# A change to a kernel

A Trainium2 kernel in raw Bass. Each change is traced through the code before it is run; then its result is given, and at the end why.

## The inputs

From the reference program:

~~~python
kernel_name = 'mk_sandwich_d1_jaxref_r8_0d89ff'
~~~

The reference program's inputs, by name, type and shape:

~~~text
L0_attn_x: float32 [16, 256, 128]
L0_attn_w_qkv: float32 [128, 384]
L0_attn_w_out: float32 [128, 128]
L0_attn_b_out: float32 [128]
L0_ffn_ln1_w: float32 [2, 128]
L0_ffn_ln1_b: float32 [2, 128]
L0_ffn_ln2_w: float32 [2, 128]
L0_ffn_ln2_b: float32 [2, 128]
L0_ffn_wq: float32 [2, 128, 128]
L0_ffn_wk: float32 [2, 128, 128]
L0_ffn_wv: float32 [2, 128, 128]
L0_ffn_wo: float32 [2, 128, 128]
L0_ffn_bq: float32 [2, 128]
L0_ffn_bk: float32 [2, 128]
L0_ffn_bv: float32 [2, 128]
L0_ffn_bo: float32 [2, 128]
L0_ffn_gate_w: float32 [2, 128, 8]
L0_ffn_gate_b: float32 [2, 8]
L0_ffn_e_w1: float32 [2, 8, 128, 512]
L0_ffn_e_b1: float32 [2, 8, 512]
L0_ffn_e_w2: float32 [2, 8, 512, 128]
L0_ffn_e_b2: float32 [2, 8, 128]
~~~

## The kernel

This version passes the check below. Parts that the changes do not touch are left out, as marked.

~~~python
from contextlib import ExitStack
import numpy as np
import concourse.bass as bass
from concourse import mybir
ALU = mybir.AluOpType
ACT = mybir.ActivationFunctionType
AX = mybir.AxisListType
F32 = mybir.dt.float32
BF16 = mybir.dt.bfloat16
I32 = mybir.dt.int32
U32 = mybir.dt.uint32
P = 128
H = 16
HD = P // H
HG = 4
NG = H // HG
E = 8
TOP = 2
EPS = 1e-5
SCALE = float(HD) ** -0.5
MASKED = -1e30
TERM = [(0, 0), (0, 1), (0, 2), (1, 0), (1, 1), (2, 0)]
TERMS = len(TERM)
ROWS = TERMS * HD
SHIFT = P - 2
NPRE, NRSTD, NRES, NSPLIT = 4, 4, 14, 3
STACK_DMAS = TERMS
NTOP, NPLACE = 6, 7
def need(eng, sem, value):
    if isinstance(value, int) and value <= 0:
        return
    eng.wait_ge(sem, value)
def build(nc, x_in, w_qk, w_v, w_o, b_qk, b_v, b_o, ln1, ln2, gate_w, gate_b, e_w1, e_b1, e_w2, e_b2, out):
    B, T, D = x_in.shape
    assert D == P and T == 2 * P and B % 2 == 0 and B >= 10
    L, _, _, DFF = e_w1.shape
    FC = DFF // P
    NT = B * 2
    MAXJ = B
    JOBS = TOP * B + E
    REG = (MAXJ + 1) * T
    pe, act, dve, pool, sp = nc.tensor, nc.scalar, nc.vector, nc.gpsimd, nc.sync
    with ExitStack() as ctx:
        def sb(name, shape, dt=F32):
            return ctx.enter_context(nc.sbuf_tensor(name, shape, dt))
        def sem(name):
            return ctx.enter_context(nc.semaphore(name))
        bank = [ctx.enter_context(nc.psum_tensor(f"bank{i}", [P, 512], F32)) for i in range(8)]
# ... lines 49 to 51 left out
        rank_bank, sum_bank = post_bank[:, T + 4 * E:T + 6 * E], post_bank[:, T + 6 * E:T + 7 * E]
        x_all = sb("x_all", [P, NT, P])
        f_all = sb("f_all", [P, NT, P])
        hT_all = sb("hT_all", [P, NT * P])
# ... lines 56 to 73 left out
        iota_e = sb("iota_e", [P, E])
        pre_st = sb("pre_st", [P, 2, 6])
        pre_mv = sb("pre_mv", [P, 2, 2, 2])
        pre_r = sb("pre_r", [P, 2, 2])
# ... lines 78 to 96 left out
        post_r = sb("post_r", [P, 2, 2])
        st2 = sb("st2", [P, 2, 6])
        mv2 = sb("mv2", [P, 2, 2, 2])
        r2 = sb("r2", [P, 2, 2])
# ... lines 101 to 113 left out
        before = sb("before", [P, P], BF16)
# ... lines 115 to 145 left out
        x_routed = nc.dram_tensor("x_routed", [E * REG + T, P], F32, kind="Internal").ap()
        y_routed = nc.dram_tensor("y_routed", [JOBS * T, P], F32, kind="Internal").ap()
# ... lines 148 to 151 left out
        expert_ld = [sem("expert_ld0"), sem("expert_ld1")]
        pre_stats, pre_rstd, xn_ok = sem("pre_stats"), sem("pre_rstd"), sem("xn_ok")
        xT_ps, xT_sb, qk_ps, v_ps = sem("xT_ps"), sem("xT_sb"), sem("qk_ps"), sem("v_ps")
        qkf_sb, split, v_sb = sem("qkf_sb"), sem("split"), sem("v_sb")
# ... lines 156 to 160 left out
        o1_ps, attn_n, o2_ps, onT_sb, o3_ps = sem("o1_ps"), sem("attn_n"), sem("o2_ps"), sem("onT_sb"), sem("o3_ps")
        res, post_rstd = sem("res"), sem("post_rstd")
        hT_ps, hT_sb, lg_ps, lg_sb = sem("hT_ps"), sem("hT_sb"), sem("lg_ps"), sem("lg_sb")
        gate_v, gate_a, gate_p = sem("gate_v"), sem("gate_a"), sem("gate_p")
# ... lines 165 to 176 left out
        SMALL = 12 * 16
# ... lines 178 to 180 left out
            def __init__(self, v, par, phase):
                self.v, self.par, self.phase = v, par, phase
                self.b = v - phase * B
        def item(step, d):
            n, par, phase, lo, hi = step
            if isinstance(n, int):
                v = n + d
                return Item(v, v % 2, v // B) if lo <= v < hi else None
            return Item(n + d, (par + d) % 2, phase)
        def step_phase(step):
            n, par, phase, lo, hi = step
            return 2 if lo == 2 * B else 1
        def group(step, k, lag):
            d, g = divmod(k - lag, NG)
            return item(step, d), g
        def run_steps(eng, slot, lo, hi):
            def peeled(a, b):
                for n in range(a, b):
                    for k in range(NG):
                        slot((n, n % 2, None, lo, hi), k)
            at = lo - (3 if hi == 3 * B else 2)
            for phase in range(lo // B, hi // B):
                first, last = phase * B + (6 if phase == 1 else 4), phase * B + B - (4 if phase == 2 else 2)
                peeled(at, first)
                with eng.Fori(first, last - 1, 2) as n:
                    for d in range(2):
                        for k in range(NG):
# ... lines 208 to 210 left out
        def alone(eng):
            eng.sem_inc(waited, 1)
        def unit(i, g, u):
            return 12 * i.v + 3 * g + u + 1
        def stack_ready(i):
            return 8 * STACK_DMAS * (i.v + (2 if i.par == 0 else 1))
        def rows_ready(i, g):
            return 32 * i.v + 16 * (g // 2 + 1)
# ... lines 219 to 257 left out
        def pe_values(i, g, half):
            G = 4 * i.v + g
# ... lines 260 to 272 left out
        def pe_max_T(i, g):
            G = 4 * i.v + g
            pe.wait_ge(negmax, 2 * G + 2)
            need(pe, mT_sb, G)
            o = mid_bank[0:2 * HG, 0:P].bitcast(BF16)
            for qb in range(2):
                m = nc.tensor.transpose(o[:, qb * P:(qb + 1) * P],
                                        mparts[:, g % 2, qb].rearrange("p a h -> p (a h)"), identb[:])
            m.then_inc(maxT_ps, 1)
        def pe_xT(i):
            pe.wait_ge(xn_ok, 2 * i.v + 2)
            need(pe, qkf_sb, 4 * i.v)
            for j in range(2):
                m = nc.tensor.transpose(pre_bank[:, j * P:(j + 1) * P], xn[:, i.par, j], ident[:])
            m.then_inc(xT_ps, 1)
        def pe_qk(i):
            pe.wait_ge(xT_sb, i.v + 1)
            if i.v - 4 >= B if isinstance(i.v, int) else i.phase > 0:
                pe.wait_ge(hT_sb, i.v - 4 - B + 1)
            for t in range(2):
                m = nc.tensor.matmul(pre_bank[:, t * T:(t + 1) * T], wqk_s[:, i.phase, t], xT[:, i.par],
                                     start=True, stop=True)
            m.then_inc(qk_ps, 1)
        def pe_v(i):
            for j in range(2):
                m = nc.tensor.matmul(v_bank[:, j * P:(j + 1) * P], xT[:, i.par, j * P:(j + 1) * P],
                                     wv_s[:, i.phase], start=True, stop=True)
            m.then_inc(v_ps, 1)
        def pe_o1(i, qb):
            if qb == 0:
                pe.wait_ge(ot_sb, 4 * i.v + 4)
                need(pe, res, NRES * (i.v - 1) + 1)
            else:
                pe.wait_ge(attn_n, 4 * i.v + 2)
            for g in range(NG):
                m = nc.tensor.transpose(post_bank[:, g * P:(g + 1) * P], oT[:, i.par, g, qb * P:(qb + 1) * P],
                                        ident[:])
            m.then_inc(o1_ps, 1)
        def pe_o2(i):
            pe.wait_ge(attn_n, 4 * i.v + 4)
            for qb in range(2):
                m = nc.tensor.transpose(post_bank[:, qb * P:(qb + 1) * P], on[:, i.par, qb], ident[:])
            m.then_inc(o2_ps, 1)
        def pe_o3(i):
            pe.wait_ge(onT_sb, i.v + 1)
            for qb in range(2):
                m = nc.tensor.matmul(post_bank[:, qb * P:(qb + 1) * P], onT[:, i.par, qb * P:(qb + 1) * P],
                                     wo_s[:, i.phase], start=True, stop=True)
            m.then_inc(o3_ps, 1)
        def pe_hT(i):
            pe.wait_ge(res, NRES * i.v + NRES)
            end = (2 if i.v < 2 * B else 3) * B if isinstance(i.v, int) else None
            pe.wait_ge(qkf_sb, 4 * (min(i.v + 4, end) if end else i.v + 4))
            for j in range(2):
                m = nc.tensor.transpose(pre_bank[:, T + j * P:T + (j + 1) * P], hn[:, i.par, j], ident[:])
            m.then_inc(hT_ps, 1)
        def pe_logits(i):
            pe.wait_ge(hT_sb, i.v - B + 1)
            need(pe, lg_sb, i.v - B)
            for j in range(2):
                m = nc.tensor.matmul(lg_bank[:, j * E:(j + 1) * E], hT[:, i.par, j * P:(j + 1) * P],
                                     gw_s[:, 0], start=True, stop=True)
            m.then_inc(lg_ps, 1)
        def pe_rank(i):
            u = i.v - B
            pe.wait_ge(placed, NPLACE * u + 2)
            a = either[:].rearrange("p t e -> p (t e)")
            nc.tensor.matmul(rank_bank, before[:], a, start=True, stop=False, skip_group_check=True)
            nc.tensor.matmul(rank_bank[:, E:2 * E], onesb[:], either[:, 0], start=False, stop=True,
                             skip_group_check=True)
            nc.tensor.matmul(sum_bank, onesb[:], either[:, 0], start=True, stop=False, skip_group_check=True)
            nc.tensor.matmul(sum_bank, onesb[:], either[:, 1], start=False, stop=True,
                             skip_group_check=True).then_inc(rank_ps, 1)
        def pe_slot(step, k):
            first = item(step, -4)
            cur, nxt, nxt2, old, older, oldest = (item(step, d) for d in (0, 1, 2, -1, -2, -3))
            (ie, ge), (iv, gv), (im, gm) = group(step, k, 2), group(step, k, 3), group(step, k, 1)
            if cur:
                pe_max(cur, k, 0)
            if ie:
                pe_scores(ie, ge, 0)
            if k == 0 and nxt:
                pe_qk(nxt)
            if k == 3 and old:
                if nxt:
                    pe.wait_ge(v_sb, nxt.v + 1)
                if oldest and oldest.phase == 1:
                    pe.wait_ge(lg_sb, oldest.v - B + 1)
                if first and first.phase == 1:
                    pe.wait_ge(placed, NPLACE * (first.v - B) + 4)
                pe_o1(old, 0)
            if im:
                pe_max_T(im, gm)
            if cur:
                pe_max(cur, k, 1)
            if ie:
                pe_scores(ie, ge, 1)
# ... lines 370 to 373 left out
            if k == 3 and older and older.phase > 0:
                pe_hT(older)
            if cur:
                pe_max(cur, k, 2)
            if ie:
                pe_scores(ie, ge, 2)
            if iv:
                pe_values(iv, gv, 1)
            if k == 0 and older:
                pe_o3(older)
            if k == 1 and older and (nxt or oldest and oldest.phase == 1):
                pe.wait_ge(res, NRES * older.v + 1)
            if k == 1 and oldest and oldest.phase == 1:
                pe_logits(oldest)
            if k == 1 and first and first.phase == 1:
                pe_rank(first)
            if k == 1 and nxt:
                pe_v(nxt)
            if k == 3 and older and older.phase > 0 and nxt2:
                pe.wait_ge(hT_sb, older.v - B + 1)
            if k == 3 and nxt2:
                pe_xT(nxt2)
            if k == 3 and old:
                pe_o1(old, 1)
        def act_exp(i, g, u):
            act.wait_ge(sT_ps, unit(i, g, u))
            if u == 0:
                need(act, pv_ps, 4 * i.v + g - 1)
            bk = exp_bank[(g + u) % 2]
            if u == 0:
                o, s = prob1[:, g % 2].rearrange("p h q -> p (h q)"), bk[:]
            else:
                o, s = prob0[:, g % 2, 2 * u - 2:2 * u].rearrange("p h q -> p (h q)"), bk[:]
            nc.scalar.activation(o, s, ACT.Exp, scale=SCALE).then_inc(exp_done, 1)
        def act_oT(i, g):
            act.wait_ge(pv_ps, 4 * i.v + g + 1)
            if g == 0:
                need(act, o1_ps, 2 * (i.v - 2) + 2)
            nc.scalar.copy(oT[:, i.par, g], pv_bank[:, 0:T]).then_inc(ot_sb, 1)
        def act_qk(i, t):
            if t == 0:
                act.wait_ge(qk_ps, i.v + 1)
                need(act, split, NSPLIT * (i.v - 1) + 1)
                need(act, stack_dma[i.par], stack_ready(i) - 16 * STACK_DMAS)
            for o in (qkf[:, t], parts[:, i.par, t, 0]):
                nc.scalar.activation(o, pre_bank[:, t * T:(t + 1) * T], ACT.Identity,
                                     bias=bqk_s[:, i.phase, t:t + 1]).then_inc(qkf_sb, 1)
        def act_part(i):
            act.wait_ge(split, NSPLIT * i.v + 1)
            nc.scalar.copy(parts[:, i.par, :, 1], rest[:]).then_inc(split, 1)
        def act_slot(step, k):
            cur, nxt, nxt2, old, older = (item(step, d) for d in (0, 1, 2, -1, -2))
            (ie, ge), (io, go) = group(step, k, 2), group(step, k, 4)
            if io:
# ... lines 428 to 452 left out
            if k == 0 and nxt:
                act_qk(nxt, 1)
            if k == 3 and nxt2:
                act.wait_ge(xT_ps, nxt2.v + 1)
                need(act, v_ps, nxt2.v - 1)
                nc.scalar.activation(xT[:, nxt2.par], pre_bank[:, 0:T], ACT.Identity,
                                     scale=ln1_s[:, nxt2.phase, 0:1], bias=ln1_s[:, nxt2.phase, 1:2])\
                  .then_inc(xT_sb, 1)
        def dve_reduce(i, g, u):
            dve.wait_ge(max_ps, unit(i, g, u))
            if u == 0:
                need(dve, negmax, 2 * (4 * i.v + g) - 2)
            bk = max_bank[(g + u) % 2]
            if u == 0:
                o, s = negm[:, g % 2, 0], bk[:].rearrange("p (h k) -> p h k", h=HG)
            else:
                o, s = negm[:, g % 2, 1, 2 * u - 2:2 * u], bk[:].rearrange("p (h k) -> p h k", h=2)
            nc.vector.tensor_reduce(o, s, AX.X, ALU.max, negate=True).then_inc(max_done, 1)
        def dve_split_max(i, g):
            G = 4 * i.v + g
            dve.wait_ge(max_done, unit(i, g, 2))
            need(dve, maxT_ps, G - 1)
            nc.vector.tensor_copy(mparts[:, g % 2, :, 0], negm[:, g % 2]).then_inc(negmax, 1)
            dve.wait_ge(negmax, 2 * G + 1)
            nc.vector.tensor_tensor(mparts[:, g % 2, :, 1], negm[:, g % 2], mparts[:, g % 2, :, 0],
                                    ALU.subtract).then_inc(negmax, 1)
        def dve_mT(i, g):
            dve.wait_ge(maxT_ps, 4 * i.v + g + 1)
            need(dve, row_dma[g % 2], rows_ready(i, g) - 16)
            nc.vector.tensor_copy(mT[:, g % 2], mid_bank[0:2 * HG, 0:P].bitcast(BF16)).then_inc(mT_sb, 1)
        def dve_norm(i, qb):
            dve.wait_ge(o1_ps, 2 * i.v + qb + 1)
            o = post_bank[:].rearrange("p (h c) -> p h c", c=32)
            need(dve, o2_ps, i.v - 1)
            nc.vector.reciprocal(rden[:, qb], o[:, :, HD]).then_inc(attn_n, 1)
            dve.wait_ge(attn_n, 4 * i.v + 2 * qb + 1)
            nc.vector.tensor_tensor(on[:, i.par, qb].rearrange("p (h d) -> p h d", d=HD), o[:, :, 0:HD],
                                    rden[:, qb].unsqueeze(2).to_broadcast([P, H, HD]),
                                    ALU.mult).then_inc(attn_n, 1)
        def dve_stats(src, st, s, base):
            need(dve, s, base)
            alone(dve)
            for j in range(2):
                nc.vector.bn_stats(st[:, j], src[j]).then_inc(s, 1)
        def dve_moments(st, mv, s, base):
            dve.wait_ge(s, base + 2)
            alone(dve)
            for j in range(2):
                nc.vector.bn_aggr(mv[:, j], st[:, j]).then_inc(s, 1)
        def tiles(t, i):
            return [t[:, bass.ds(2 * i.b + j, 1), :].rearrange("p a d -> p (a d)") for j in range(2)]
        def pair(t, i):
            return t[:, bass.ds(2 * i.b, 2), :]
        def dve_normal(dst, src, mv, r, s, last=1):
            for j in range(2):
                nc.vector.tensor_scalar(dst[j], src[j], mv[:, j, 0:1], r[:, j:j + 1],
                                        ALU.subtract, ALU.mult).then_inc(s, last if j else 1)
        def dve_residual(i):
            base = NRES * i.v
            dve.wait_ge(o3_ps, i.v + 1)
            nc.vector.tensor_tensor(att[:, i.par], post_bank[:, 0:T].rearrange("p (j d) -> p j d", j=2),
                                    bo_s[:, i.phase:i.phase + 1].to_broadcast([P, 2, P]),
                                    ALU.add).then_inc(res, 1)
            if i.phase > 0:
                dve.wait_ge(res, base + 1)
                nc.vector.tensor_tensor(pair(f_all, i), pair(f_all, i), att[:, i.par], ALU.add).then_inc(res, 1)
        def summed(i):
            return NRES * i.v + (2 if i.phase > 0 else 1)
        def dve_residual_stats(i):
            src = tiles(f_all, i) if i.phase > 0 else [att[:, i.par, j] for j in range(2)]
            dve_stats(src, post_st, res, summed(i))
        def dve_residual_moments(i):
            need(dve, post_rstd, NRSTD * (i.v - 2) + 2)
            dve_moments(post_st, post_mv[:, i.par], res, summed(i))
        def dve_normalise(i):
            dve.wait_ge(post_rstd, NRSTD * i.v + (2 if i.phase == 0 else NRSTD))
            if i.phase > 0:
                need(dve, hT_ps, i.v - B - 1)
                if i.phase == 1:
                    need(dve, hk_sb, i.v - B - 1)
                dve_normal([hn[:, i.par, j] for j in range(2)], tiles(f_all, i), post_mv[:, i.par],
                           post_r[:, i.par], res, NRES - 7)
            else:
                att_j = [att[:, i.par, j] for j in range(2)]
                dve_normal(att_j, att_j, post_mv[:, i.par], post_r[:, i.par], res)
        def dve_x(i):
            dve.wait_ge(res, NRES * i.v + 7)
            nc.vector.tensor_tensor(pair(x_all, i), pair(x_all, i), att[:, i.par], ALU.add).then_inc(res, 1)
        def dve_f(i):
            dve.wait_ge(post_rstd, NRSTD * i.v + NRSTD)
            dve_normal(tiles(f_all, i), tiles(x_all, i), mv2[:, i.par], r2[:, i.par], res)
        def dve_values(i):
            dve.wait_ge(v_ps, i.v + 1)
            need(dve, pv_ps, 4 * (i.v - 2) + 4)
            for j in range(2):
                m = nc.vector.tensor_tensor(vaug[:, i.par, j, :, 0:HD],
                                            v_bank[:, j * P:(j + 1) * P].rearrange("p (h d) -> p h d", h=H),
                                            bv_s[:, i.phase].rearrange("p (h d) -> p h d", h=H), ALU.add)
            m.then_inc(v_sb, 1)
        def dve_logits(i):
            dve.wait_ge(lg_ps, i.v - B + 1)
            need(dve, top, NTOP * (i.v - B))
            nc.vector.tensor_tensor(lgt[:], lg_bank.rearrange("p (j e) -> p j e", j=2),
                                    gb_s[:, 0:1].to_broadcast([P, 2, E]), ALU.add).then_inc(lg_sb, 1)
        def dve_top(i, piece):
            u = i.v - B
            at = NTOP * u
            if piece == 0:
                dve.wait_ge(lg_sb, u + 1)
                need(dve, top, at)
                alone(dve)
                for j in range(2):
                    nc.vector.max(out=mx[:, j], in_=lgt[:, j]).then_inc(top, 1)
            elif piece == 1:
                dve.wait_ge(top, at + 2)
                alone(dve)
                for j in range(2):
                    nc.vector.max_index(out=mi[:, j], in_max=mx[:, j], in_values=lgt[:, j]).then_inc(top, 1)
                gap = gap_all[:, bass.ds(2 * i.b, 2)]
                nc.vector.tensor_tensor(gap, mx[:, :, 1], mx[:, :, 0], ALU.subtract).then_inc(top, 1)
            else:
                dve.wait_ge(top, at + 4)
                alone(dve)
                nc.vector.tensor_copy(expert_all[:, bass.ds(2 * i.b, 2)], mi[:, :, 0:TOP]).then_inc(top, 1)
        def dve_place(i, piece):
            u = i.v - B
            at = NPLACE * u
            expert = expert_all[:, bass.ds(2 * i.b, 2)]
            place = place_all[:, bass.ds(2 * i.b, 2)]
            if piece == 0:
                dve.wait_ge(top, NTOP * u + NTOP)
                need(dve, placed, at)
                alone(dve)
                nc.vector.tensor_tensor(onehot[:].rearrange("p t r e -> p (t r) e"),
                                        expert.rearrange("p t r -> p (t r)").unsqueeze(2)
                                        .to_broadcast([P, 2 * TOP, E]),
                                        iota_e[:].unsqueeze(1).to_broadcast([P, 2 * TOP, E]),
                                        ALU.is_equal).then_inc(placed, 1)
            elif piece == 1:
                dve.wait_ge(placed, at + 1)
                need(dve, rank_ps, u)
                nc.vector.tensor_tensor(either[:], onehot[:, :, 0], onehot[:, :, 1], ALU.add).then_inc(placed, 1)
            elif piece == 2:
                dve.wait_ge(rank_ps, u + 1)
                nc.vector.tensor_tensor(places[:], rank_bank.rearrange("p (t e) -> p t e", t=2),
                                        counts[:].unsqueeze(1).to_broadcast([P, 2, E]), ALU.add)\
                  .then_inc(placed, 1)
                dve.wait_ge(placed, at + 3)
                nc.vector.tensor_tensor(counts[:], sum_bank, counts[:], ALU.add).then_inc(placed, 1)
            elif piece == 3:
                dve.wait_ge(placed, at + 4)
                for t in range(2):
                    m = nc.vector.tensor_tensor(picked[:, t], onehot[:, t],
                                                places[:, t:t + 1].to_broadcast([P, TOP, E]), ALU.mult)
                m.then_inc(placed, 1)
            elif piece == 4:
                dve.wait_ge(placed, at + 5)
                nc.vector.tensor_reduce(place, picked[:], AX.X, ALU.add).then_inc(placed, 1)
            else:
                dve.wait_ge(placed, at + 6)
                need(dve, x_sent[i.par], sent(i) - 16 * 2 * TOP)
                nc.vector.scalar_tensor_tensor(out=x_at[:, i.par], in0=expert, scalar=float(REG), in1=place,
                                               op0=ALU.mult, op1=ALU.add).then_inc(placed, 1)
        def sent(i):
            return 8 * 2 * TOP * (i.v - B + (2 if i.par == 0 else 1))
        def dve_combine(i, rank):
            u = i.v - 2 * B
            if rank == 0:
                dve.wait_ge(y_fetch[i.par], fetched(i))
            else:
                dve.wait_ge(combined, 4 * u + 2)
            for t, f in enumerate(tiles(f_all, i)):
                nc.vector.scalar_tensor_tensor(out=f, in0=y_got[:, i.par, t, rank],
                                               scalar=weight_all[:, bass.ds(2 * i.b + t, 1), rank], in1=f,
                                               op0=ALU.mult, op1=ALU.add).then_inc(combined, 1)
        def fetched(i):
            return 8 * 2 * TOP * (i.v - 2 * B + (2 if i.par == 0 else 1))
        def dve_mean(i):
            dve.wait_ge(hT_sb, i.v - B + 1)
            nc.vector.tensor_reduce(hmean[:, bass.ds(i.b, 1)], hT_all[:, bass.ds(i.b * T, T)], AX.X,
                                    ALU.add).then_inc(lg_sb, 1)
        def dve_input(i):
            if i.phase == 0:
                dve.wait_ge(*((x_first, 16) if isinstance(i.v, int) and i.v < 4 else (x_rest, 16)))
            elif i.phase == 1:
                dve.wait_ge(res, NRES * (i.v - B) + NRES)
            else:
                dve.wait_ge(combined, 4 * (i.v - 2 * B) + 4)
            return tiles(x_all if i.phase == 0 else f_all, i)
        def dve_slot(step, k):
            cur, nxt, nxt2, old, older, oldest, first = (item(step, d) for d in (0, 1, 2, -1, -2, -3, -4))
            im, gm = group(step, k, 1)
            ranked, placing = oldest and oldest.phase == 1, first and first.phase == 1
            if cur:
                dve_reduce(cur, k, 0)
            if im:
                dve_mT(im, gm)
            if k == 0 and older:
                dve_norm(older, 1)
            if k == 1 and older:
                dve_residual(older)
            if k == 3 and nxt2:
                dve.wait_ge(pre_rstd, 2 * nxt2.v + 2)
                need(dve, xT_ps, nxt2.v - 1)
                dve_normal([xn[:, nxt2.par, j] for j in range(2)], tiles(x_all if nxt2.phase == 0 else f_all, nxt2),
                           pre_mv[:, nxt2.par], pre_r[:, nxt2.par], xn_ok)
            if k == 2 and nxt2:
                dve_stats(dve_input(nxt2), pre_st, pre_stats, NPRE * nxt2.v)
            if k == 3 and ranked:
                dve_top(oldest, 0)
            if k == 3 and placing:
                dve_place(first, 3)
            if cur:
                dve_reduce(cur, k, 1)
            if k == 2 and nxt2:
                need(dve, pre_rstd, 2 * (nxt2.v - 2) + 2)
                dve_moments(pre_st, pre_mv[:, nxt2.par], pre_stats, NPRE * nxt2.v)
            if k == 1 and older:
                dve_residual_stats(older)
            if k == 0 and placing:
                dve_place(first, 0)
            if k == 3 and ranked:
                dve_top(oldest, 1)
            if k == 3 and placing:
                dve_place(first, 4)
            if k == 2 and older:
                dve_normalise(older)
            if k == 3 and older and older.phase == 0:
                dve_stats(tiles(x_all, older), st2, res, NRES * older.v + 8)
            if k == 3 and old:
                dve_norm(old, 0)
            if k == 0 and oldest and oldest.phase == 2:
                dve_mean(oldest)
            if cur:
                dve_reduce(cur, k, 2)
                dve_split_max(cur, k)
            if k == 0 and oldest and oldest.phase == 0:
                dve_f(oldest)
            if k == 1 and older:
                dve_residual_moments(older)
            if k == 2 and nxt:
                dve_values(nxt)
            if k == 2 and placing:
                dve_place(first, 2)
            if k == 2 and ranked:
                dve_logits(oldest)
            if k < TOP and nxt2 and nxt2.phase == 2:
                dve_combine(nxt2, k)
            if k == 0 and placing:
                dve_place(first, 1)
            if k == 3 and ranked:
                dve_top(oldest, 2)
            if k == 3 and placing:
                dve_place(first, 5)
            if k == 2 and older and older.phase == 0:
                dve_x(older)
            if k == 3 and older and older.phase == 0:
                need(dve, post_rstd, NRSTD * (older.v - 2) + 4)
                dve_moments(st2, mv2[:, older.par], res, NRES * older.v + 8)
        def pool_rstd(mv, r, s, base, last=1):
            alone(pool)
            nc.gpsimd.tensor_scalar(r, mv[:, :, 1], EPS, None, ALU.add).then_inc(s, 1)
            pool.wait_ge(s, base + 1)
            nc.gpsimd.tensor_tensor(r, r, power[:], ALU.pow).then_inc(s, last)
        def pool_select(i, g, u):
            pool.wait_ge(exp_done, unit(i, g, 2 * u))
            alone(pool)
            t = prob1[:, g % 2] if u == 0 else prob0[:, g % 2, :, 0:P]
            nc.gpsimd.affine_select(out=t, in_=t, compare_op=ALU.is_ge, fill=0.0, base=0,
                                    pattern=[[0, HG], [1, P]], channel_multiplier=-1).then_inc(sel_done, 1)
        def pool_rest(i):
            base = NSPLIT * i.v
            pool.wait_ge(qkf_sb, 4 * i.v + 4)
            need(pool, split, base)
            alone(pool)
            nc.gpsimd.tensor_tensor(rest[:], qkf[:], parts[:, i.par, :, 0], ALU.subtract).then_inc(split, 1)
        def pool_part(i):
            pool.wait_ge(split, NSPLIT * i.v + 2)
            alone(pool)
            nc.gpsimd.tensor_tensor(parts[:, i.par, :, 2], rest[:], parts[:, i.par, :, 1],
                                    ALU.subtract).then_inc(split, 1)
        def pool_send(i, n):
            t, rank = divmod(n, TOP)
            if n == 0:
                pool.wait_ge(placed, NPLACE * (i.v - B) + NPLACE)
                pool.wait_ge(hk_sb, i.v - B + 1)
                alone(pool)
            nc.gpsimd.indirect_dma_start(
                x_routed, bass.IndirectOffsetOnAxis(ap=x_at[:, i.par, t, rank:rank + 1], axis=0),
                hk[:, i.par, t], None).then_inc(x_sent[i.par], 16)
        def pool_fetch(i, n):
            u = i.v - 2 * B
            t, rank = divmod(n, TOP)
            if n == 0:
                pool.wait_ge(table, NTABLE)
                if isinstance(i.v, int) and i.b < 2:
                    for par in range(2):
                        pool.wait_ge(y_sent[par], 8 * JOBS)
                need(pool, combined, 4 * (u - 1))
                need(pool, y_fetch[i.par], fetched(i) - 16 * 2 * TOP)
                alone(pool)
                nc.gpsimd.tensor_copy(y_at[:, i.par], y_at_all[:, bass.ds(2 * i.b, 2)]).then_inc(fetch_at, 1)
                pool.wait_ge(fetch_at, u + 1)
                alone(pool)
            nc.gpsimd.indirect_dma_start(
                y_got[:, i.par, t, rank], None, y_routed,
                bass.IndirectOffsetOnAxis(ap=y_at[:, i.par, t, rank:rank + 1], axis=0))\
                .then_inc(y_fetch[i.par], 16)
        def pool_slot(step, k):
            nxt, nxt2, older, oldest, first = (item(step, d) for d in (1, 2, -2, -3, -4))
            ie, ge = group(step, k, 2)
            if k == 2 and older:
                pool.wait_ge(res, summed(older) + 4)
                pool_rstd(post_mv[:, older.par], post_r[:, older.par], post_rstd, NRSTD * older.v,
                          1 if older.phase == 0 else NRSTD - 1)
            if k == 0 and oldest and oldest.phase == 0:
                pool.wait_ge(res, NRES * oldest.v + 12)
                pool_rstd(mv2[:, oldest.par], r2[:, oldest.par], post_rstd, NRSTD * oldest.v + 2)
            if ie:
                pool_select(ie, ge, 0)
            if k == 2 and nxt2:
                pool.wait_ge(pre_stats, NPRE * nxt2.v + 4)
                need(pool, xn_ok, 2 * (nxt2.v - 2) + 2)
                pool_rstd(pre_mv[:, nxt2.par], pre_r[:, nxt2.par], pre_rstd, 2 * nxt2.v)
            if ie:
                pool_select(ie, ge, 1)
            if k == 0 and nxt:
                pool_rest(nxt)
            if k == 1 and nxt:
                pool_part(nxt)
            nxt3 = item(step, 3) if step_phase(step) == 2 else None
            if nxt3:
                pool_fetch(nxt3, k)
            sending = first if k == 3 else item(step, -5)
            if sending and sending.phase == 1:
                pool_send(sending, (k + 1) % NG)
            if k == 3 and oldest and oldest.phase == 1:
                pool.wait_ge(res, NRES * oldest.v + NRES)
                need(pool, x_sent[oldest.par], sent(oldest) - 16 * 2 * TOP)
                alone(pool)
                nc.gpsimd.tensor_copy(hk[:, oldest.par], hn[:, oldest.par]).then_inc(hk_sb, 1)
        def sp_stack(i):
            sp.wait_ge(split, NSPLIT * i.v + NSPLIT)
            need(sp, sT_ps, 12 * (i.v - 2) + 12)
            alone(sp)
            qk = parts[:, i.par].rearrange("p w a t -> p (w a) t")
            for t, (a, b) in enumerate(TERM):
                sp.dma_start(stack[t * HD:(t + 1) * HD, i.par].rearrange("p h w t -> p (h w) t"),
                             qk[:, a:b + 4:b + 3 - a]).then_inc(stack_dma[i.par], 16)
        def sp_slot(step, k):
            nxt = item(step, 1)
            im, gm = group(step, k, 1)
            if im:
                sp.wait_ge(mT_sb, 4 * im.v + gm + 1)
                alone(sp)
                need(sp, sT_ps, 12 * (im.v - 2) + 3 * gm + 3)
                alone(sp)
                sp.dma_start(stack[SHIFT:P, im.par, HG * gm:HG * (gm + 1), 0],
                             mT[:, gm % 2, :]).then_inc(row_dma[gm % 2], 16)
            if k == 2 and nxt:
                sp_stack(nxt)
        block = ctx.enter_context(nc.Block())
        RUNS = [(0, 2 * B), (2 * B, 3 * B)]
        CHOSEN, G0 = 12, 15
        NTABLE_JOBS, NTABLE = 18, 26
        def dve_tables():
            n = [0]
            def step(ins):
                n[0] += 1
                ins.then_inc(table, 1)
                dve.wait_ge(table, n[0])
            def view(shape):
                size = int(np.prod(shape[1:]))
                names = "abc"[:len(shape) - 1]
                spec = "p (" + " ".join(names) + ") -> p " + " ".join(names)
                return tb[:, 0:size].rearrange(spec, **dict(zip(names[1:], shape[2:])))
            dve.wait_ge(placed, NPLACE * B)
            t = view([P, E, MAXJ])
            step(nc.vector.tensor_copy(t, counts[:].unsqueeze(2).to_broadcast([P, E, MAXJ])))
            step(nc.vector.scalar_tensor_tensor(out=t, in0=t, scalar=1.0 / T,
                                                in1=iota_j[:, 0:MAXJ].unsqueeze(1).to_broadcast([P, E, MAXJ]),
                                                op0=ALU.mult, op1=ALU.is_gt))
            step(nc.vector.tensor_reduce(nj[:], t, AX.X, ALU.add))
            t = view([P, E, E])
            step(nc.vector.tensor_tensor(t, earlier[:], nj[:].unsqueeze(1).to_broadcast([P, E, E]), ALU.mult))
            step(nc.vector.tensor_reduce(js[:], t, AX.X, ALU.add))
            step(nc.vector.tensor_tensor(total[:], js[:, E - 1:E], nj[:, E - 1:E], ALU.add))
            t = view([P, JOBS, E])
            mask, start, row, spare, idle = (jt[:, i] for i in range(5))
            jobs_wide = iota_j[:].unsqueeze(2).to_broadcast([P, JOBS, E])
            starts = js[:].unsqueeze(1).to_broadcast([P, JOBS, E])
            step(nc.vector.tensor_tensor(t, jobs_wide, starts, ALU.is_ge))
            step(nc.vector.tensor_reduce(mask, t, AX.X, ALU.add))
            step(nc.vector.tensor_tensor(t, t, starts, ALU.mult))
            step(nc.vector.tensor_reduce(start, t, AX.X, ALU.max))
            step(nc.vector.tensor_scalar(job_e[:], mask, 1.0, None, ALU.subtract))
            step(nc.vector.tensor_tensor(row, iota_j[:], start, ALU.subtract))
            step(nc.vector.tensor_scalar(spare, mask, 1.0, float(REG), ALU.subtract, ALU.mult))
            step(nc.vector.scalar_tensor_tensor(out=row, in0=row, scalar=float(T), in1=spare, op0=ALU.mult,
                                                op1=ALU.add))
            step(nc.vector.tensor_tensor(idle, iota_j[:], total[:].to_broadcast([P, JOBS]), ALU.is_ge))
            step(nc.vector.tensor_scalar(row, row, float(E * REG), None, ALU.min))
            step(nc.vector.scalar_tensor_tensor(out=job_row[:], in0=idle, scalar=float(E * REG), in1=row,
                                                op0=ALU.mult, op1=ALU.max))
            step(nc.vector.scalar_tensor_tensor(out=pad_row[:], in0=iota_e[:], scalar=float(REG), in1=counts[:],
                                                op0=ALU.mult, op1=ALU.add))
            assert n[0] == NTABLE_JOBS
            t = view([P, NT * TOP, E])
            flat = [a[:].rearrange("p t r -> p (t r)") for a in (expert_all, place_all, y_at_all)]
            step(nc.vector.tensor_copy(t, flat[0].unsqueeze(2).to_broadcast([P, NT * TOP, E])))
            step(nc.vector.tensor_tensor(t, t, iota_e[:].unsqueeze(1).to_broadcast([P, NT * TOP, E]), ALU.is_equal))
            step(nc.vector.tensor_tensor(t, t, js[:].unsqueeze(1).to_broadcast([P, NT * TOP, E]), ALU.mult))
            step(nc.vector.tensor_reduce(flat[0], t, AX.X, ALU.add))
            step(nc.vector.scalar_tensor_tensor(out=flat[2], in0=flat[0], scalar=float(T), in1=flat[1],
                                                op0=ALU.mult, op1=ALU.add))
            dve.wait_ge(gate_a, 1)
            step(nc.vector.tensor_scalar(weight_all[:, :, 0], gap_all[:], 1.0, None, ALU.add))
            step(nc.vector.reciprocal(weight_all[:, :, 0], weight_all[:, :, 0]))
            step(nc.vector.tensor_tensor(weight_all[:, :, 1], gap_all[:], weight_all[:, :, 0], ALU.mult))
            assert n[0] == NTABLE
        def act_gap():
            act.wait_ge(top, NTOP * B)
            nc.scalar.activation(gap_all[:], gap_all[:], ACT.Exp).then_inc(gate_a, 1)
        def dve_gate():
            n = [0]
            N = B
            dve.wait_ge(lg_sb, 2 * B)
            nc.vector.tensor_tensor(gtmp[:, 0], hmean[:].unsqueeze(2).to_broadcast([P, B, E]),
                                    gw_s[:, 1:2].to_broadcast([P, B, E]), ALU.mult).then_inc(gate_p, 1)
            dve.wait_ge(gate_p, 2)
            lg = logits[:]
            nc.vector.scalar_tensor_tensor(out=lg, in0=pre_bank[:, 0:B * E].rearrange("p (b e) -> p b e", e=E),
                                           scalar=1.0 / T, in1=gb_s[:, 1:2].to_broadcast([P, B, E]),
                                           op0=ALU.mult, op1=ALU.add).then_inc(gate_p, 1)
            dve.wait_ge(gate_p, 3)
            def step(ins):
                n[0] += 1
                ins.then_inc(gate_v, 1)
                dve.wait_ge(gate_v, n[0])
            def wide(i):
                return gsm[:, i, 0:N].unsqueeze(2).to_broadcast([P, N, E])
            iota = iota_e[:].unsqueeze(1).to_broadcast([P, N, E])
            cur = lg
            for r in range(2):
                t, oh = gtmp[:, 1, 0:N], gtmp[:, 2, 0:N]
                step(nc.vector.tensor_reduce(gsm[:, r, 0:N], cur, AX.X, ALU.max))
                step(nc.vector.tensor_tensor(t, cur, wide(r), ALU.is_equal))
                step(nc.vector.scalar_tensor_tensor(out=t, in0=t, scalar=-100.0, in1=iota, op0=ALU.mult,
                                                    op1=ALU.add))
                step(nc.vector.tensor_reduce(gsm[:, 2 + r, 0:N], t, AX.X, ALU.min))
                if r == 0:
                    step(nc.vector.tensor_tensor(oh, t, wide(2 + r), ALU.is_equal))
                    step(nc.vector.scalar_tensor_tensor(out=gtmp[:, 3, 0:N], in0=oh, scalar=-3e38, in1=lg,
                                                        op0=ALU.mult, op1=ALU.add))
                    cur = gtmp[:, 3, 0:N]
            step(nc.vector.tensor_tensor(gsm[:, 4, 0:N], gsm[:, 1, 0:N], gsm[:, 0, 0:N], ALU.subtract))
            step(nc.vector.tensor_scalar(chosen[:], gsm[:, 2:4, 0:N], 100.0, None, ALU.add))
# ... lines 910 to 915 left out
        def act_gate():
            act.wait_ge(gate_v, CHOSEN - 1)
            N = B
            nc.scalar.activation(gsm[:, 5, 0:N], gsm[:, 4, 0:N], ACT.Exp).then_inc(gate_a, 1)
        def pe_gate():
            pe.wait_ge(gate_p, 1)
            nc.tensor.matmul(pre_bank[:, 0:B * E], ones[:], gtmp[:, 0, 0:B].rearrange("p b e -> p (b e)"),
                             start=True, stop=True).then_inc(gate_p, 1)
        def pe_hidden(j, par, rows):
            pe.wait_ge(w1_got, j + 1)
            need(pe, gelu_done, FC * (j - 1))
            for c in range(FC):
                m = nc.tensor.matmul(bank[2 * par + c // 2][:, (c % 2) * T:(c % 2 + 1) * T],
                                     w1_job[:, par, c * P:(c + 1) * P], rows, start=True, stop=True)
                if c % 2:
                    m.then_inc(h_ps, 1)
        def pe_output(j, par):
            pe.wait_ge(w2_got, j + 1)
            pe.wait_ge(gelu_done, FC * j + FC)
            need(pe, acc, 2 * (j - 1))
            for t in range(2):
                for c in range(FC):
                    m = nc.tensor.matmul(bank[4 + par][:, t * P:(t + 1) * P],
                                         hid[:, par, c, t * P:(t + 1) * P], w2_job[:, par, c],
                                         start=(c == 0), stop=(c == FC - 1))
            m.then_inc(y_ps, 1)
        def act_gelu(j, par):
            need(act, y_ps, j - 1)
            act.wait_ge(b1_got, j + 1)
            for c in range(FC):
                if c % 2 == 0:
                    act.wait_ge(h_ps, 2 * j + c // 2 + 1)
                nc.scalar.activation(hid[:, par, c], bank[2 * par + c // 2][:, (c % 2) * T:(c % 2 + 1) * T],
                                     ACT.Gelu, bias=b1_job[:, par, c:c + 1]).then_inc(gelu_done, 1)
        def pool_w1(j, par, table_entry):
            e = nc.gpsimd.value_load(table_entry, min_val=0, max_val=E - 1)
            need(pool, h_ps, 2 * j - 2)
            alone(pool)
            nc.gpsimd.tensor_copy(w1_job[:, par:par + 1], w1_s[:, bass.ds(e, 1)]).then_inc(w1_got, 1)
        def dve_w2(layer, j, par, e):
            need(dve, y_ps, j - 1)
            need(dve, acc if layer == 0 else bias_add,
                 2 * j - 2 if layer == 0 else j - 1 - JOBS)
            alone(dve)
            nc.vector.tensor_copy(w2_job[:, par:par + 1], w2_s[:, bass.ds(e, 1)])
            nc.vector.tensor_copy(b2_job[:, par:par + 1], b2_all[:, bass.ds(e, 1)]).then_inc(w2_got, 1)
        def dve_b1(layer, j, par, e):
            need(dve, gelu_done, FC * (j - 1))
            alone(dve)
            nc.vector.tensor_copy(b1_job[:, par:par + 1], b1_s[:, layer, bass.ds(e, 1)]).then_inc(b1_got, 1)
        def expert_of(table_entry):
            return nc.vector.value_load(table_entry, min_val=0, max_val=E - 1)
        def run_jobs(eng, body, ahead=2):
            for j in range(2):
                body(j, j)
            with eng.Fori(2, JOBS - ahead - 1, 2) as j:
                for par in range(2):
                    body(j + par, par)
            for j in range(JOBS - ahead, JOBS):
                body(j, j % 2)
        def ahead(j, d):
            return not isinstance(j, int) or j + d < JOBS
        def times(j, par):
            return 8 * (j + (2 if par == 0 else 1))
        def pe_jobs():
            def rows_T(j, par):
                pe.wait_ge(x_got[par], times(j, par))
                need(pe, xjT_sb, j - 1)
                for t in range(2):
                    m = nc.tensor.transpose(bank[6 + par][:, t * P:(t + 1) * P], xj[:, par, t], ident[:])
                m.then_inc(xjT_ps, 1)
            def hidden(j, par):
                pe.wait_ge(xjT_sb, j + 1)
                pe_hidden(j, par, xjT[:, par])
            def body(j, par):
                if ahead(j, 2):
                    rows_T(j + 2, par)
                if ahead(j, 1):
                    hidden(j + 1, 1 - par)
                pe_output(j, par)
# ... lines 996 to 1001 left out
            def rows_T(j, par):
                act.wait_ge(xjT_ps, j + 1)
                need(act, h_ps, 2 * j - 2)
                nc.scalar.activation(xjT[:, par], bank[6 + par][:, 0:T], ACT.Identity,
                                     scale=ln2_s[:, 0, 0:1], bias=ln2_s[:, 0, 1:2]).then_inc(xjT_sb, 1)
            def body(j, par):
                if ahead(j, 2):
                    rows_T(j + 2, par)
                if ahead(j, 1):
                    act_gelu(j + 1, 1 - par)
# ... lines 1012 to 1015 left out
        def entry(table, j):
            return table[0:1, j:j + 1] if isinstance(j, int) else table[0:1, bass.ds(j, 1)]
        def pool_jobs():
            def body(j, par):
                if ahead(j, 2):
                    pool_w1(j + 2, par, entry(job_e, j + 2))
            pool.wait_ge(expert_ld[0], 32)
            pool.wait_ge(table, NTABLE_JOBS)
            for j in range(2):
                pool_w1(j, j, entry(job_e, j))
            run_jobs(pool, body)
        def dve_jobs():
            def body(j, par):
                if ahead(j, 2):
                    e = expert_of(entry(job_e, j + 2))
                    dve_b1(0, j + 2, par, e)
                dve.wait_ge(y_ps, j + 1)
                need(dve, y_sent[par], times(j, par) - 16)
                nc.vector.tensor_tensor(yj[:, par], bank[4 + par][:, 0:T].rearrange("p (t d) -> p t d", t=2),
                                        b2_job[:, par:par + 1].to_broadcast([P, 2, P]),
                                        ALU.add).then_inc(acc, 2)
                if ahead(j, 2):
                    dve_w2(0, j + 2, par, e)
# ... lines 1039 to 1045 left out
            def load(j, par):
                row = nc.sync.value_load(entry(job_row, j), min_val=0, max_val=E * REG)
                need(sp, xjT_ps, j - 1)
                alone(sp)
                sp.dma_start(xj[:, par], x_routed[bass.ds(row, T)].rearrange("(t p) d -> p t d", p=P))\
                  .then_inc(x_got[par], 16)
            def body(j, par):
                if ahead(j, 4):
                    load(j + 4, par)
                sp.wait_ge(acc, 2 * j + 2)
                alone(sp)
                at = bass.ds(j * T, T)
                sp.dma_start(y_routed[at].rearrange("(t p) d -> p t d", p=P), yj[:, par]).then_inc(y_sent[par], 16)
# ... lines 1059 to 1071 left out
            def rows(b):
                return hT_all[:, bass.ds(b * T, T)]
            def body(b, last):
                j = JOBS + TOP * b
                pe_hidden(j + 1, 1, rows(b))
                pe_output(j, 0)
                if not last:
                    pe_hidden(j + 2, 0, rows(b + 1))
                pe_output(j + 1, 1)
# ... lines 1081 to 1086 left out
        def act_experts():
            with act.Fori(0, B) as b:
                for r in range(TOP):
                    act_gelu(JOBS + TOP * b + r, r)
        def pool_experts():
            pool.wait_ge(gate_v, CHOSEN)
            pool.wait_ge(expert_ld[1], 32)
            with pool.Fori(0, B) as b:
                for r in range(TOP):
                    pool_w1(JOBS + TOP * b + r, r, chosen[0:1, r, bass.ds(b, 1)])
# ... lines 1097 to 1130 left out
        def _(_):
            sp.dma_start(x_all[:, 0:8], x_dram[:, 0:8]).then_inc(x_first, 16)
            for t, d in ((wqk_s, w_qk), (bqk_s, b_qk), (ln1_s, ln1), (wv_s, w_v), (wo_s, w_o)):
                sp.dma_start(t[:], d).then_inc(small_ld, 16)
            sp.dma_start(x_all[:, 8:NT], x_dram[:, 8:NT]).then_inc(x_rest, 16)
            sp.wait_ge(qstack_ok, 1)
            sp.wait_ge(vconst_ok, 7)
# ... lines 1138 to 1142 left out
            with sp.Fori(0, B) as b:
                sp.wait_ge(fin_x, b + 1)
                alone(sp)
                sp.dma_start(out_dram[:, bass.ds(2 * b, 2), :], x_all[:, bass.ds(2 * b, 2), :]).then_inc(out_dma, 16)
            sp.wait_ge(out_dma, 16 * B)
        @block.gpsimd
# ... lines 1149 to 1185 left out
            def load_experts(l):
                act.dma_start(w1_s[:], e_w1[l].rearrange("e d f -> d e f")).then_inc(expert_ld[l], 16)
                act.dma_start(w2_s[:].rearrange("p e c d -> p (e c) d"),
                              e_w2[l].rearrange("e (c p) d -> p (e c) d", p=P)).then_inc(expert_ld[l], 16)
# ... lines 1190 to 1201 left out
        def _(_):
# ... lines 1203 to 1219 left out
            def final(n):
                for par in range(2):
                    i = Item(n + par, par, 0)
                    dve_stats(tiles(f_all, i), st2, fin_v, 4 * i.v)
                    dve_moments(st2, mv2[:, par], fin_v, 4 * i.v)
                for par in range(2):
                    i = Item(n + par, par, 0)
                    dve.wait_ge(fin_p, 2 * i.v + 2)
                    dve_normal([hn[:, par, j] for j in range(2)], tiles(f_all, i), mv2[:, par], r2[:, par], fin_n)
                    dve.wait_ge(fin_n, 2 * i.v + 2)
                    nc.vector.tensor_tensor(pair(x_all, i), pair(x_all, i), hn[:, par], ALU.add).then_inc(fin_x, 1)
            with dve.Fori(0, B - 1, 2) as n:
                final(n)
        @block.tensor
        def _(_):
            pe.wait_ge(const_ok, 12)
            pe.wait_ge(vconst_ok, 7)
            pe.wait_ge(small_ld, SMALL)
            run_steps(pe, pe_slot, *RUNS[0])
            pe_jobs()
            run_steps(pe, pe_slot, *RUNS[1])
            pe_gate()
            pe_experts()
def kernel(**inputs):
# ... lines 1244 to 1249 left out
    def by_feature(w):
        return w.reshape(-1, H, HD).transpose(0, 2, 1).reshape(w.shape)
    def rows(vectors):
        return np.stack(vectors)
    def columns(vectors):
        return np.stack(vectors, axis=-1)
# ... lines 1256 to 1279 left out
    args = [nc.dram_tensor(k, v.shape, mybir.dt.from_np(v.dtype), kind="ExternalInput").ap()
            for k, v in arrays.items()]
    out = nc.dram_tensor("out", x.shape, F32, kind="ExternalOutput").ap()
# ... lines 1283 to 1286 left out
~~~

## The check

Each version is built for the chip and then run in the instruction-level simulator with its race detector on. The run must end, and the outputs must be finite and agree with the reference within bounds. A version can fail by a data race, a semaphore race, a deadlock, NaN or inf, wrong values, a read of memory that it has not written, or a refusal by the build. The simulator fills memory that was never written with NaN and refuses most reads of bytes that still belong to an earlier tile. The race detector takes semaphore waits and drains, with what follows from them, as order. Queue order serves between TensorE's matmuls and transposes, except in the row-tile case below; on another engine it does not order a compute instruction's write after an earlier compute instruction's read, whatever the distance. It also counts as data races, when nothing orders them, two engines on one PSUM bank and 32-partition quadrant, reads included; two matmuls from different row tiles of one tiling mode into one bank and quadrant; and two Pool instructions in which different Q7 cores both read or both write the same 16 partitions, the cores being counted from each operand's start partition. A wait on an engine's compute instruction covers its earlier compute instructions. Most reads of SBUF or PSUM bytes last written under another tensor's name are refused, padding included.

## Change 1, to the kernel above

~~~diff
--- before.py
+++ after.py
@@ -656,8 +656,6 @@
                 need(dve, xT_ps, nxt2.v - 1)
                 dve_normal([xn[:, nxt2.par, j] for j in range(2)], tiles(x_all if nxt2.phase == 0 else f_all, nxt2),
                            pre_mv[:, nxt2.par], pre_r[:, nxt2.par], xn_ok)
-            if k == 2 and nxt2:
-                dve_stats(dve_input(nxt2), pre_st, pre_stats, NPRE * nxt2.v)
             if k == 3 and ranked:
                 dve_top(oldest, 0)
             if k == 3 and placing:
@@ -690,6 +688,8 @@
                 dve_f(oldest)
             if k == 1 and older:
                 dve_residual_moments(older)
+            if k == 1 and nxt2:
+                dve_stats(dve_input(nxt2), pre_st, pre_stats, NPRE * nxt2.v)
             if k == 2 and nxt:
                 dve_values(nxt)
             if k == 2 and placing:
~~~

### Trace

1. Hunk one removes, in `dve_slot`, the guarded call `if k == 2 and nxt2: dve_stats(dve_input(nxt2), pre_st, pre_stats, NPRE * nxt2.v)`, which stood before `dve_reduce(cur, k, 1)`. Hunk two adds the same call under `k == 1`, after `dve_residual_moments(older)` and before `dve_values(nxt)`. It touches `pre_st`, the semaphore `pre_stats`, the sources `x_all` or `f_all`, and the waits inside `dve_input` on `x_first`, `x_rest`, `res` and `combined`. No shape or index changes.

2. Is `pre_st` still protected when it is written earlier? The call begins with `need(dve, s, base)`, base = 4v. Item v-1 contributes two increments from stats and two from `dve_moments`, so `pre_stats` reaches 4v only after the last `bn_aggr` of item v-1 has read `pre_st`. For v=0 nothing is needed. For v=1 the wait is 4, and item 0's moments were issued at k=2 of the preceding step, so the value arrives. The moments of the same item still stand at k=2 and wait for `base + 2`. No overwrite is possible.

3. Can Pool miscount on `pre_stats`? Pool waits `NPRE * nxt2.v + 4` at k=2. DVE starts item v+1's stats at k=1 of the next step, after its k=3 `dve.wait_ge(pre_rstd, 2 * nxt2.v + 2)`, which Pool satisfies only after passing its own wait. The order of increments holds; `pre_mv` and `pre_r` are used where they were.

4. Phase 0 inputs. Step n=-2 has nxt2=0; stats at k=1 wait `x_first` at 16, raised by the first SP load of tiles 0 to 7. Items 0 to 3 cover exactly those tiles. Item 4 onward waits `x_rest`, also a load with no dependence on DVE. The x tile written by `dve_x(older)` belongs to item n-2, a different tile from item n+2.

5. Phase 1 inputs. Take B=10, n=8, nxt2=10. The wait is `res` at 14*0+14 = 14. Item 0 gives 1 residual, 2 stats, 2 moments, 2 normalise, 1 from `dve_x`, 2 stats, 2 moments, 2 from `dve_f`: 14, the last at step 3, k=0. In general nxt2.v - B = n-8, whose `dve_f` ran at step n-5. That wait covers the writes to `f_all`, and the earlier slot does not outrun them. The last phase 1 item, 19, needs item 9 and is met at step 12. The first run therefore keeps its order.

6. Phase 2 inputs: who raises `combined`, and when? `dve_input` executes `dve.wait_ge(combined, 4 * (i.v - 2 * B) + 4)`. The printed increments are the two in `dve_combine`, one per tile, so each rank adds 2. The call is `if k < TOP and nxt2 and nxt2.phase == 2: dve_combine(nxt2, k)`: rank 0 at k=0 and rank 1 at k=1. In the text of the slot this line lies below the new stats call.

7. Hand run for B=10, second run starting at 2B-3 = 17. At n=17, nxt2 would be 19, below lo=20, so it is None; Pool fetches item 20 during k=0..3. At n=18, nxt2=20, u=0. At k=0, rank 0 waits `y_fetch[0]` at 8*4*2 = 64, met by four fetches of 16, and `combined` becomes 2. At k=1, DVE reaches the moved stats and waits for `combined` >= 4. The rank 1 combine, which would add 2 and 3->4, is later in this same DVE stream. Can another engine supply it? Pool only waits on `combined` in `pool_fetch`; nothing printed on another engine increments it.

8. Could `cur` or `older` work change that? At n=18 in this run both are None, since 18 and 16 lie below 20, so the slot at k=1 consists of the stats call followed by the combine. The wait sits in DVE's own stream ahead of its only source. A middle trip, u=4, would ask for 20 with 18 reached: the same shortage. The old place at k=2 came after rank 1 at k=1, so its wait was reachable.

9. Which comes first? Steps 2 to 5 leave the first run and the data orders intact; parts of `run_steps` and the expert jobs are left out, but the printed signature and peeled loop give the step numbers used. The operands and engine are unchanged, so no new legality question arises. The expected end is DVE stopped at its first phase 2 stats, with `combined` at 2 and 4 demanded, on every schedule, and every later consumer of item 20 waiting behind it.

Verdict before the run: it deadlocks (chance of passing: 2 in 100).

### Result

The version deadlocked.

~~~text
DeadlockException: Deadlock detected!
simulate(): machine quiescent with 5 timeline(s) still parked — deadlock:
  Core 0: DVE waits for an instruction of its own.
  The program has branches, so an instruction said to be still to come may never run.
  Core 0: DVE is stuck at I-9099 (EventSemaphore, just before kernel.py:496): combined (Sem171) is 2 and must be >= 4. DVE I-9103 (TensorScalarPtr, kernel.py:625) would add 1, but comes 3 instructions after this wait, on the same engine; 37 more instructions would add to it.
  Core 0: PL is stuck at I-2855 (EventSemaphore, just before kernel.py:714): pre_stats (Sem109) is 128 and must be >= 132. DVE I-9100 (BNStats, kernel.py:496) would add 1, but comes 1 instruction after I-9099, where DVE is stuck; 39 more instructions would add to it.
  Core 0: ACT is stuck at I-5014 (EventSemaphore, just before kernel.py:458): xT_ps (Sem112) is 32 and must be >= 33. PE I-15158 (Matmult, kernel.py:286) would add 1, but comes 2 instructions after I-15156, where PE is stuck; 9 more instructions would add to it.
  Core 0: PE is stuck at I-15156 (EventSemaphore, just before kernel.py:286): xn_ok (Sem111) is 64 and must be >= 66. DVE I-9112 (TensorScalarPtr, kernel.py:508) would add 1, but comes 9 instructions after I-9099, where DVE is stuck; 19 more instructions would add to it.
  Core 0: SP is stuck at I-1036 (EventSemaphore, just before kernel.py:800): split (Sem117) is 96 and must be >= 99. PL I-2868 (TensorTensor, kernel.py:728) would add 1, but comes 8 instructions after I-2855, where PL is stuck; 29 more instructions would add to it.
~~~

## Trying a fix

Steps 6 to 8 found this fault. The message's DVE wait has `combined` at 2 against 4, before the `bn_stats` line 496, with the rank 1 `dve_combine` behind it. The repair keeps the stats at `k == 1` but puts them below that combine.

~~~diff
--- before.py
+++ after.py
@@ -689,6 +689,4 @@
             if k == 1 and older:
                 dve_residual_moments(older)
-            if k == 1 and nxt2:
-                dve_stats(dve_input(nxt2), pre_st, pre_stats, NPRE * nxt2.v)
             if k == 2 and nxt:
                 dve_values(nxt)
@@ -699,4 +697,6 @@
             if k < TOP and nxt2 and nxt2.phase == 2:
                 dve_combine(nxt2, k)
+            if k == 1 and nxt2:
+                dve_stats(dve_input(nxt2), pre_st, pre_stats, NPRE * nxt2.v)
             if k == 0 and placing:
                 dve_place(first, 1)
~~~

Rank 1 now raises `combined` to 4u+4 before the stats ask for it. The first run passed this place already, and the calls stepped over there are all at `k == 2`. `pre_st` stays guarded by `pre_stats`, and Pool's count of 4v+4 is closed before the next item's stats by the `pre_rstd` wait at `k == 3`. The small risk is a wait in a left-out part of the second run that the deadlock hid. Chance of passing: 95 in 100.

The patched version passed the check.

The pass confirms that DVE now gets through both runs with the stats at `k == 1`, and that the check finds no race on `pre_st` or `f_all` there; the patched version was not run on a chip. The patch cures the fault by issue order alone and adds no wait. It gives up only the place above `dve_combine(nxt2, k)` within the slot. No second place shows the same slip.

## Why change 1 failed

The rule comes from the code and the message: an engine cannot pass a wait whose only source is later in its own stream. The wait in `dve_input` asks for this order but cannot bring it about on its own engine; before the change the stats stood at `k == 2`, after both ranks, so the wait could be met.

A chip would hang too, since the Trainium skill gives VectorE a strict FIFO queue and names unsatisfiable semaphore waits as a cause of hangs. The chip was not run.

The trace in hindsight. The forecast of a deadlock was right. Step 7 decided it, and step 6 had placed the source below the wait; both hold. The example B=10 was a choice, since `assert` allows it; the message implies B=16, because 128 is 4 per item for 32 items, and the arithmetic carries over: item 2B is met at n=2B-2 with u=0. Recounted: 14 increments of `res` for a phase 0 item, 64 for `y_fetch[0]`, and 20 against 18 at u=4. The deadlock message already showed that the first run passes the moved stats without a stall, as steps 2 to 5 argued; the pass of the patched version, with the stats still at `k == 1`, adds that the second run gets through as well. Step 9 noted that `run_steps` is partly left out; the stop agrees with the peeled loop used in step 7.

To carry over. When a call that contains a wait is moved earlier on one engine, list the instructions that raise its semaphore. Check, in each phase branch, that the increments its count needs from the same engine still come before it, and that those it needs from other engines do not depend on an instruction behind it.
